# A change to a kernel

A Trainium2 kernel in raw Bass. Each change is traced through the code before it is run; then its result is given, and at the end why.

## The inputs

From the reference program:

~~~python
kernel_name = 'mk_early_fusion_embed_d1_tok_img768_r4_8785c7'
~~~

The reference program's inputs, by name, type and shape:

~~~text
x: float32 [64, 3, 224, 224]
x_txt: int32 [64, 77]
L0_tok_W: float32 [192, 768]
L0_tok_b: float32 [192]
L0_tok_class_token: float32 [192]
L0_tok_pos_emb: float32 [197, 192]
L0_txt_emb: float32 [8000, 192]
L0_txt_Wq: float32 [64, 192]
L0_txt_bq: float32 [192]
L0_txt_Wk: float32 [64, 192]
L0_txt_bk: float32 [192]
L0_txt_Wv: float32 [64, 192]
L0_txt_bv: float32 [192]
L0_txt_Wf: float32 [192, 192]
L0_txt_bf: float32 [192]
L0_txt_g1: float32 [192]
L0_txt_b1: float32 [192]
L0_txt_g2: float32 [192]
L0_txt_b2: float32 [192]
L0_attn_Wq: float32 [192, 256]
L0_attn_Wk: float32 [192, 256]
L0_attn_Wv: float32 [192, 256]
L0_attn_Wo: float32 [256, 192]
L0_attn_Wg: float32 [192, 192]
L0_ffn_ln_w: float32 [192]
L0_ffn_w_router: float32 [192, 16]
L0_ffn_wi: float32 [16, 192, 768]
L0_ffn_wo: float32 [16, 768, 192]
~~~

## The kernel

This version passes the check below. Parts that the changes do not touch are left out, as marked.

~~~python
from contextlib import ExitStack
import numpy as np
import concourse.bass as bass
from concourse import mybir
F32 = mybir.dt.float32
I32 = mybir.dt.int32
BF16 = mybir.dt.bfloat16
ALU = mybir.AluOpType
ACT = mybir.ActivationFunctionType
AX = mybir.AxisListType
ds = bass.ds
BATCH = 64
TXT = 77
IMG = 196
SEQ = 1 + IMG + TXT
D = 192
D0, D1 = 128, 64
VOCAB = 8000
PATCH = 768
KP = PATCH // 128
TH = 12
# ... lines 22 to 30 stand in the diff
LN_EPS = 1e-5
C_OFF = (0, 99, 197)
C_LEN = (99, 98, 77)
CH = 99
NC_ = 3
PADT = C_OFF[2] + CH
KD = D // 96
AH, AD = 4, 64
DIM = AH * AD
AT0, AT1, AT2 = 0, SEQ, SEQ + (SEQ - C_OFF[1])
ATW = AT2 + C_LEN[2]
EXP = 16
# ... lines 43 to 51 left out
class Chain:
    def __init__(self, engine, sem):
        self.engine, self.sem, self.base, self.n = engine, sem, 0, 0
    def step(self, instruction):
        instruction.then_inc(self.sem, 1)
        self.n += 1
    def settle(self):
        self.engine.wait_ge(self.sem, self.base + self.n)
    def enter(self, offset):
        self.outer, self.base, self.n = (self.base + self.n, self.base + self.n + offset, 0)
# ... lines 62 to 64 left out
        self.base, self.n = self.start + per_turn * turns, 0
class Scope:
    def __init__(self, nc, ctx, prefix):
        self.nc, self.ctx, self.prefix = nc, ctx, prefix
    def sb(self, name, shape, dt=F32):
        return self.ctx.enter_context(self.nc.sbuf_tensor(f"{self.prefix}_{name}", shape, dt))
    def ps(self, name, shape, dt=F32):
        return self.ctx.enter_context(self.nc.psum_tensor(f"{self.prefix}_{name}", shape, dt))
    def sem(self, name):
        return self.ctx.enter_context(self.nc.semaphore(f"{self.prefix}_{name}"))
def text_phase(nc, io, txt, ident, sems):
    with ExitStack() as ctx:
        S = Scope(nc, ctx, "t")
        S.sem = lambda name: sems.sem(f"t_{name}")
        h = S.sb("h", [128, 2, BATCH * TXT])
        ids = S.sb("ids", [TXT, BATCH], I32)
# ... lines 81 to 104 stand in the diff
        rstd = S.sb("rstd", [128, 2])
        minus_half = S.sb("minus_half", [128, 2])
        shift = S.sb("shift", [128, 2])
        aff1 = S.sb("aff1", [128, 2, 2])
        aff2 = S.sb("aff2", [128, 2, 2])
        tb = S.sb("tb", [128, 2, 2, FCOL])
# ... lines 111 to 141 stand in the diff
            sp.dma_start(pos[:], io["pos"]).then_inc(loaded, 16)
            sp.dma_start(wqk[:], io["wqk"]).then_inc(loaded, 16)
            sp.dma_start(wv[:], io["wv"]).then_inc(loaded, 16)
# ... lines 145 to 228 stand in the diff
                        q = 2 * j + par
                        act.wait_ge(u_ready, layer * FSTEPS + q + 1)
                        act.activation(tb[:, par, 0, :], h[:, 0, ds(q * FCOL, FCOL)], ACT.Identity,
                                       scale=aff1[:, 0, 0:1], bias=aff1[:, 1, 0:1])
                        act.activation(tb[0:D1, par, 1, :], h[0:D1, 1, ds(q * FCOL, FCOL)], ACT.Identity,
                                       scale=aff1[0:D1, 0, 1:2], bias=aff1[0:D1, 1, 1:2]).then_inc(t_ready, 1)
            act.wait_ge(aff2_ready, LAYERS + 1)
            with act.Fori(0, BATCH // 2) as j:
                for par in range(2):
                    b = 2 * j + par
                    act.wait_ge(y_stored, b + 1)
                    act.activation(tb[:, par, 0, 0:TXT], h[:, 0, cols(b)], ACT.Identity,
                                   scale=aff2[:, 0, 0:1], bias=aff2[:, 1, 0:1])
                    act.activation(tb[0:D1, par, 1, 0:TXT], h[0:D1, 1, cols(b)], ACT.Identity,
                                   scale=aff2[0:D1, 0, 1:2], bias=aff2[0:D1, 1, 1:2]).then_inc(y_ready, 1)
# ... lines 244 to 319 stand in the diff
                        lo, hi = tb[:, par, 0, :], tb[0:D1, par, 1, :]
                        pe.matmul(ps_s[:, par, 0:FCOL], wf[:, 0, 0:D0], lo, start=True, stop=False)
                        pe.matmul(ps_s[:, par, 0:FCOL], wf[0:D1, 1, 0:D0], hi, start=False, stop=True)
                        pe.matmul(ps_s[0:D1, 2 + par, 0:FCOL], wf[:, 0, D0:D], lo, start=True, stop=False)
                        pe.matmul(ps_s[0:D1, 2 + par, 0:FCOL], wf[0:D1, 1, D0:D], hi, start=False, stop=True).then_inc(f_ready, 1)
            with pe.Fori(0, BATCH // 2) as j:
                for par in range(2):
                    pe.wait_ge(y_ready, 2 * j + par + 1)
                    pe.transpose(ps_s[0:TXT, par, 0:D0], tb[:, par, 0, 0:TXT], ident[:])
                    pe.transpose(ps_s[0:TXT, par, D0:D], tb[0:D1, par, 1, 0:TXT], ident[0:D1, 0:D1]).then_inc(y_turned, 1)
        @block.vector
# ... lines 331 to 337 stand in the diff
            ch.step(dve.tensor_scalar(ids_low[:], ids[:], 0.0, float(VOCAB), ALU.is_lt, ALU.mult))
            ch.settle()
            ch.step(dve.tensor_tensor(ids_wrapped[:], ids[:], ids_low[:], ALU.add))
            ch.settle()
            dve.tensor_scalar(ids_ok[:], ids_wrapped[:], 0.0, float(VOCAB - 1), ALU.max, ALU.min).then_inc(ids_ready, 1)
            dve.memset(aff2[:, 0, :], 1.0)
            ch.step(dve.memset(aff2[:, 1, :], 0.0))
            ch.step(dve.memset(mv[:], 1.0))
            ch.settle()
# ... lines 347 to 393 stand in the diff
                ch.settle()
                dve.tensor_scalar(var_eps[:], mv[:, :, 1], BN_EPS, None, ALU.add).then_inc(var_ready, 1)
                dve.wait_ge(rstd_ready, n)
                ch.step(dve.tensor_tensor(aff[:, 0, :], vecs[:, which, :], rstd[:], ALU.mult))
                ch.settle()
# ... lines 399 to 424 stand in the diff
                with dve.Fori(0, FSTEPS // 2) as j:
                    for par in range(2):
                        q = 2 * j + par
                        ch.base, ch.n = base + done + q, 0
                        dve.wait_ge(f_ready, layer * FSTEPS + q + 1)
                        dve.scalar_tensor_tensor(out=h[:, 0, ds(q * FCOL, FCOL)], in0=ps_s[:, par, 0:FCOL], scalar=vecs[:, 0, 0:1],
                                                 in1=tb[:, par, 0, :], op0=ALU.add, op1=ALU.add)
                        ch.step(dve.scalar_tensor_tensor(out=h[0:D1, 1, ds(q * FCOL, FCOL)], in0=ps_s[0:D1, 2 + par, 0:FCOL],
                                                         scalar=vecs[0:D1, 0, 1:2], in1=tb[0:D1, par, 1, :], op0=ALU.add, op1=ALU.add))
                        ch.settle()
                        dve.bn_stats(out=stats[:, 0, ds(q, 1), :], in_=h[:, 0, ds(q * FCOL, FCOL)])
                        dve.bn_stats(out=stats[0:D1, 1, ds(q, 1), :], in_=h[0:D1, 1, ds(q * FCOL, FCOL)]).then_inc(u_ready, 1)
                ch.base, ch.n = base, done + FSTEPS
                dve.wait_ge(u_ready, (layer + 1) * FSTEPS + 2)
                dve.sem_inc(passed_dve, 1)
# ... lines 440 to 442 left out
            with dve.Fori(0, BATCH // 2) as j:
                for par in range(2):
                    b = 2 * j + par
                    dve.wait_ge(y_turned, b + 1)
                    dve.tensor_copy(txt[:, ds(b, 1), :], ps_s[0:TXT, par, 0:D]).then_inc(y_stored, 1)
def carry(engine, sem):
    engine.sem_inc(sem, 1)
def fusion_phase(nc, io, out, txt, ident, rows_dram, table_dram, run, sems):
    with ExitStack() as ctx:
        S = Scope(nc, ctx, "f")
        S.sem = lambda name: sems.sem(f"f_{name}")
# ... lines 454 to 456 left out
        bias = S.sb("bias", [CH, 2, D])
        wq = S.sb("wq", [96, KD, DIM])
        wk = S.sb("wk", [96, KD, DIM])
        wv = S.sb("wv", [96, KD, DIM])
# ... lines 461 to 466 left out
        ones = S.sb("ones", [CH, CH], BF16)
        rank = S.sb("rank", [CH, NC_, EXP])
        minus_half = S.sb("minus_half", [CH, NC_])
# ... lines 470 to 494 left out
        eq, less, ex = (S.sb(n, [CH, NC_, EXP]) for n in ("eq", "less", "ex"))
        esum = S.sb("esum", [CH, NC_])
        ranked = S.sb("ranked", [CH, NC_, EXP])
        first = S.sb("first", [CH, NC_])
# ... lines 499 to 505 left out
        loaded, made, filled = S.sem("loaded"), S.sem("made"), S.sem("filled")
        xk_in = [S.sem("xk_in0"), S.sem("xk_in1")]
        rows_out = [S.sem("rows_out0"), S.sem("rows_out1")]
        slots_out = [S.sem("slots_out0"), S.sem("slots_out1")]
        (tok_done, h_ready, text_ready, var1, rstd1, ln1, xT_turned, xT_lo, xT_hi, qk_done, qk_read, fm,
         vg_done, vg_ready, at_done, masked, num_done, o_ready, oT_turned, oT_ready, oT_high, y_done, h2_ready,
         var2, rstd2, rms_ready, l_ready, normed, base_ready, nT_turned, nT_ready, lg_done, ex_in, ex_ready,
         rp_ready, hot_ready, cum_done, slots_ready, ob_ready, pool_chain, chain, passed_dve, passed_pool) = (S.sem(n) for n in (
# ... lines 514 to 518 left out
        LOADS = 12
        MADE = 13
        def turns(engine, turn):
            for i in range(4):
                turn(i, i, i >= 0, i >= 1, i >= 2, i >= 3)
            with engine.Fori(0, BATCH // 4 - 1) as j:
                for k in range(4):
                    turn(4 * j + 4 + k, k, True, True, True, True)
            for i in range(BATCH, BATCH + 3):
                turn(i, i % 4, False, i - 1 < BATCH, i - 2 < BATCH, True)
        passed_sp = S.sem("passed_sp")
# ... lines 530 to 532 left out
        def _(sp):
            sp.dma_start(wt[:], io["w_tok"]).then_inc(loaded, 16)
            sp.dma_start(posb[:], io["pos_emb"]).then_inc(loaded, 16)
            sp.dma_start(bias[:], io["tok_bias"]).then_inc(loaded, 16)
            for t, n in ((wq, "a_wq"), (wk, "a_wk"), (wv, "a_wv"), (wg, "a_wg")):
                sp.dma_start(t[:], io[n].rearrange("(k p) n -> p k n", p=96)).then_inc(loaded, 16)
            sp.dma_start(wo[:], io["a_wo"].rearrange("(k p) n -> p k n", p=128)).then_inc(loaded, 16)
            sp.dma_start(wr[:], io["w_router"].rearrange("(k p) n -> p k n", p=96)).then_inc(loaded, 16)
            sp.dma_start(lnw[:], io["ln_w"].partition_broadcast(CH)).then_inc(loaded, 16)
            sp.dma_start(mask[:], io["mask"]).then_inc(loaded, 16)
            sp.dma_start(rank[:], io["rank"]).then_inc(loaded, 16)
            sp.wait_ge(made, MADE)
            sp.dma_start(table_dram.rearrange("(p n) o -> p (n o)", p=128), pad_ids[:]).then_inc(filled, 16)
            def load_patches(b, p2):
                sp.wait_ge(tok_done, b + 1)
                carry(sp, passed_sp)
                sp.dma_start(xk[:, p2, :, :].rearrange("p k t -> p (k t)"),
                             io["patches"][ds(b, 1), :, :].rearrange("b p n -> (b p) n")).then_inc(xk_in[p2], 16)
            def store_rows(b, q):
                sp.wait_ge(ob_ready, b + 1)
                carry(sp, passed_sp)
                for n in range(NC_):
                    rows = slice(0, C_LEN[n])
                    sp.dma_start(rows_v[ds(b, 1), C_OFF[n]:C_OFF[n] + C_LEN[n], :].rearrange("b t n -> (b t) n"),
                                 rt[rows, q, n, :]).then_inc(rows_out[q], 16)
                    sp.dma_start(out[ds(b, 1), C_OFF[n]:C_OFF[n] + C_LEN[n], :].rearrange("b t n -> (b t) n"),
                                 ob[rows, q, n, :]).then_inc(rows_out[q], 16)
# ... lines 560 to 573 left out
        def _(pool):
# ... lines 575 to 580 left out
            pool.memset(minus_half[:], -0.5).then_inc(made, 1)
            pool.memset(ones[:], 1.0).then_inc(made, 1)
            pool.iota(tid[:], [[CH, NC_]], base=0, channel_multiplier=1, allow_small_or_imprecise_dtypes=True).then_inc(made, 1)
            pool.wait_ge(made, MADE)
            pool.wait_ge(loaded, 16 * LOADS)
            pool.wait_ge(filled, 16)
            ch = Chain(pool, pool_chain)
            def turn(i, p4, a, b1, b2, c):
                p2 = p4 % 2
                if a:
                    if not isinstance(i, int) or i >= 4:
                        pool.wait_ge(l_ready, i - 3)
                    pool.tensor_copy(h[0:TXT, p4, 2, :], txt[:, ds(i, 1), :].rearrange("p b n -> p (b n)")).then_inc(text_ready, 1)
                if c:
                    pool.wait_ge(var2, i - 2)
                    pool.tensor_tensor(rs2[:], ve2[:], minus_half[:], ALU.pow).then_inc(rstd2, 1)
                    pool.wait_ge(rstd2, i - 2)
                    ch.step(pool.tensor_tensor(ms1[:], mv2[:, :, 1], rs2[:], ALU.mult))
                    ch.settle()
                    ch.step(pool.tensor_tensor(ms2[:], ms1[:], rs2[:], ALU.mult))
                    ch.settle()
                    carry(pool, passed_pool)
                    ch.step(pool.tensor_scalar(ms3[:], ms2[:], 1e-6, None, ALU.add))
                    ch.settle()
                    pool.tensor_tensor(rms[:], ms3[:], minus_half[:], ALU.pow).then_inc(rms_ready, 1)
                if a:
                    pool.wait_ge(var1, i + 1)
                    pool.tensor_tensor(rs1[:], ve1[:], minus_half[:], ALU.pow).then_inc(rstd1, 1)
                if c:
                    q = 1 - p2
                    pool.wait_ge(normed, i - 2)
                    pool.tensor_tensor(rt[:, q, :, D:2 * D], h[:, (p4 + 1) % 4, :, :], ln2[:], ALU.add).then_inc(base_ready, 1)
                    pool.wait_ge(rp_ready, i - 2)
                    carry(pool, passed_pool)
                    for n in range(NC_):
                        mm = pool.tensor_scalar(ob[:, q, n, :], rt[:, q, n, 0:D], rt[:, q, n, 2 * D:2 * D + 1], None, ALU.mult)
                    ch.step(mm)
                    ch.settle()
                    pool.tensor_tensor(ob[:, q, :, :], ob[:, q, :, :], rt[:, q, :, D:2 * D], ALU.add).then_inc(ob_ready, 1)
                    pool.wait_ge(slots_ready, i - 1)
                    carry(pool, passed_pool)
                    for n in range(NC_):
                        rows = slice(0, C_LEN[n])
                        pool.indirect_dma_start(
                            out=table_dram, out_offset=bass.IndirectOffsetOnAxis(ap=slot[rows, q, n:n + 1], axis=0),
                            in_=tid_i[rows, q, n:n + 1], in_offset=None,
                            bounds_check=EXP * REGION - 1, oob_is_err=False).then_inc(slots_out[q], 16)
# ... lines 628 to 630 left out
            done = ch.n
# ... lines 632 to 642 left out
        def _(act):
            act.wait_ge(made, MADE)
            def turn(i, p4, a, b1, b2, c):
                p2 = p4 % 2
                if b1:
                    q = 1 - p2
                    for n in range(4):
                        act.wait_ge(qk_done, 4 * (i - 1) + n + 1)
                        act.wait_ge(fm, 4 * (i - 1) + n + 1)
                        act.activation(e_sb[:, n, :], B[3 + n][:, 0:SEQ], ACT.Exp)
                        act.activation(r_sb[:, n, :], B[3 + n][:, 0:SEQ], ACT.Relu).then_inc(qk_read, 1)
                if c:
                    act.wait_ge(nT_turned, i - 2)
                    act.activation(nT[:, 0, 0:SEQ], B[1][0:96, 0:SEQ], ACT.Copy)
                    act.activation(nT[:, 1, 0:SEQ], B[2][0:96, 0:SEQ], ACT.Copy).then_inc(nT_ready, 1)
                if b1:
                    act.wait_ge(vg_done, 4 * (i - 1) + 1)
                    act.activation(va[:, q, 0:2, :, 0:AD], B[3][0:CH, :].rearrange("p (c h e) -> p c h e", c=2, h=AH), ACT.Copy)
                    act.wait_ge(vg_done, 4 * (i - 1) + 2)
                    act.activation(va[:, q, 2, :, 0:AD], B[4][0:CH, 0:DIM].rearrange("p (h e) -> p h e", h=AH), ACT.Copy)
                    act.wait_ge(vg_done, 4 * (i - 1) + 3)
                    act.activation(th[:, q, 0:2, :], B[5][0:CH, 0:2 * D].rearrange("p (c n) -> p c n", c=2), ACT.Tanh, scale=0.5)
                    act.wait_ge(vg_done, 4 * (i - 1) + 4)
                    act.activation(th[:, q, 2, :], B[6][0:CH, 0:D], ACT.Tanh, scale=0.5).then_inc(vg_ready, 1)
                if c:
                    act.wait_ge(ex_in, i - 2)
                    act.activation(ex[:], less[:], ACT.Exp).then_inc(ex_ready, 1)
                if a:
                    act.wait_ge(xT_turned, i + 1)
                    act.activation(xT[:, p2, 0, 0:SEQ], B[1][0:96, 0:SEQ], ACT.Copy).then_inc(xT_lo, 1)
                if b2:
                    act.wait_ge(oT_turned, i - 1)
                    act.activation(oT[:, 0, 0:SEQ], B[1][:, 0:SEQ], ACT.Copy).then_inc(oT_ready, 1)
            turns(act, turn)
        @block.tensor
        def _(pe):
# ... lines 679 to 689 left out
            def turned(source):
# ... lines 691 to 762 left out
            def turn(i, p4, a, b1, b2, c):
# ... lines 764 to 813 left out
        def _(dve):
# ... lines 815 to 828 left out
            def turn(i, p4, a, b1, b2, c):
# ... lines 830 to 880 left out
                if b2:
                    for n in range(8):
                        hh, part = 2 * (n // 4) + n % 2, (n % 4) // 2
# ... lines 884 to 959 left out
            done = ch.n
# ... lines 961 to 969 left out
def moe_phase(nc, io, out, ident, rows_dram, table_dram, run, sems):
    with ExitStack() as ctx:
        S = Scope(nc, ctx, "m")
        S.sem = lambda name: sems.sem(f"m_{name}")
# ... lines 974 to 992 left out
        g = S.sb("rows", [TILE, N3, ROW])
# ... lines 994 to 1002 left out
        loaded, small, made, tiles_ready = S.sem("loaded"), S.sem("small"), S.sem("made"), S.sem("tiles_ready")
# ... lines 1004 to 1033 left out
        def _(pool):
# ... lines 1035 to 1037 left out
            def gather(t, j, p):
# ... lines 1039 to 1044 left out
                pool.indirect_dma_start(
                    out=g[:, p, :], out_offset=None, in_=rows_dram,
                    in_offset=bass.IndirectOffsetOnAxis(ap=ids_g[:, p:p + 1], axis=0),
# ... lines 1048 to 1075 left out
        def _(act):
# ... lines 1077 to 1083 left out
            def x_copy(t):
# ... lines 1085 to 1087 left out
                act.activation(xr[D1:128, 1, :], ps_x[0:D1, TILE:2 * TILE], ACT.Copy).then_inc(x_ready, 1)
            act.sem_inc(x_ready, 1)
# ... lines 1090 to 1100 left out
        def _(pe):
            pe.wait_ge(loaded, 48)
            pe.wait_ge(tiles_ready, 1)
            def turn_x(t, j, p):
# ... lines 1105 to 1107 left out
                pe.transpose(ps_x[0:D1, TILE:2 * TILE], g[:, p, D0:D], ident[:]).then_inc(x_turned, 1)
# ... lines 1109 to 1153 left out
        def _(dve):
            ch = Chain(dve, chain)
            dve.sem_inc(y_ready, 3)
# ... lines 1157 to 1188 left out
            dve.sem_inc(tiles_ready, 1)
# ... lines 1190 to 1195 left out
            def finish(t, j, p):
# ... lines 1197 to 1199 left out
                dve.scalar_tensor_tensor(out=ob[:, p, :], in0=ps_y[:, 0:D], scalar=g[:, p, 2 * D:2 * D + 1], in1=g[:, p, D:2 * D],
                                         op0=ALU.mult, op1=ALU.add).then_inc(y_ready, 1)
# ... lines 1202 to 1220 left out
def build(nc, io, out):
    with ExitStack() as ctx:
        S = Scope(nc, ctx, "g")
        rows_dram = nc.dram_tensor("token_rows", [BATCH * SEQ, ROW], F32, kind="Internal").ap()
        table_dram = nc.dram_tensor("expert_table", [TABLE, 1], I32, kind="Internal").ap()
        ident = S.sb("ident", [128, 128])
        run = S.sb("run", [CH, EXP])
        made = S.sem("made")
        with nc.Block() as block:
            @block.gpsimd
            def _(pool):
                pool.memset(ident[:], 0.0).then_inc(made, 1)
# ... lines 1233 to 1241 left out
def layout(inputs):
# ... lines 1243 to 1246 left out
    r["emb"] = a["L0_txt_emb"]
    p, i = np.meshgrid(np.arange(TXT), np.arange(D // 2))
    pe = np.zeros((TXT, D), f)
    pe[:, ::2] = np.sin(p / 2500 ** (2 * i / D)).T
    pe[:, 1::2] = np.cos(p / 2500 ** (2 * i / D)).T
    pos = np.zeros((128, 2, TXT), f)
    pos[:, 0] = pe.T[0:D0]
    pos[0:D1, 1] = pe.T[D0:D]
    r["pos"] = pos
    wqk = np.zeros((SLICE + 1, 2, 3, 4, 32), f)
    for s, n in enumerate("qk"):
# ... lines 1258 to 1275 stand in the diff
    patches[:, :, :, 1:1 + IMG] = x.transpose(0, 2, 1, 3)
    r["patches"] = patches.reshape(BATCH, 128, KP * 2 * CH)
    r["w_tok"] = a["L0_tok_W"].T.reshape(KP, 128, D).transpose(1, 0, 2)
    pe = np.zeros((2 * CH, D), f)
    pe[0:1 + IMG] = a["L0_tok_pos_emb"]
    r["pos_emb"] = pe.reshape(2, CH, D).transpose(1, 0, 2)
    tb = np.zeros((2 * CH, D), f)
    tb[0] = a["L0_tok_class_token"]
    tb[1:1 + IMG] = a["L0_tok_b"]
    r["tok_bias"] = tb.reshape(2, CH, D).transpose(1, 0, 2)
    for n in ("Wq", "Wk", "Wv", "Wo", "Wg"):
# ... lines 1287 to 1299 left out
def kernel(**inputs):
# ... lines 1301 to 1304 left out
    io = {k: nc.dram_tensor(f"in_{k}", v.shape, mybir.dt.from_np(v.dtype), kind="ExternalInput").ap()
# ... lines 1306 to 1310 left out
~~~

## The check

Each version is built for the chip and then run in the instruction-level simulator with its race detector on. The run must end, and the outputs must be finite and agree with the reference within bounds. A version can fail by a data race, a semaphore race, a deadlock, NaN or inf, wrong values, a read of memory that it has not written, or a refusal by the build. The simulator fills memory that was never written with NaN and refuses most reads of bytes that still belong to an earlier tile.

## Change 1, to the kernel above

~~~diff
--- before.py
+++ after.py
@@ -22,9 +22,8 @@
 HD = D // TH
 SLICE = D // 3
 LAYERS = 2
-HS = TH * TXT
-HHALF = HS // 2
-VA = TH * (HD + 1)
+HHALF = TH * TXT // 2
+GATHERS = 4
 FCOL = 4 * TXT
 FSTEPS = BATCH // 4
 BN_EPS = 1e-5
@@ -81,24 +80,22 @@
         ids_low = S.sb("ids_low", [TXT, BATCH])
         ids_wrapped = S.sb("ids_wrapped", [TXT, BATCH])
         ids_ok = S.sb("ids_ok", [TXT, BATCH], I32)
-        ids_now = S.sb("ids_now", [TXT, 2], I32)
-        rows = S.sb("rows", [TXT, 2, D])
+        ids_now = S.sb("ids_now", [TXT, 2, GATHERS], I32)
+        rows = S.sb("rows", [TXT, 2, GATHERS, D])
         pos = S.sb("pos", [128, 2, TXT])
         wqk = S.sb("wqk", [SLICE + 1, 2, 3, 128])
-        wv = S.sb("wv", [SLICE + 1, VA])
+        wv = S.sb("wv", [SLICE + 1, D])
         wf = S.sb("wf", [128, 2, D])
         vecs = S.sb("vecs", [128, 5, 2])
-        hs = S.sb("hs", [SLICE + 1, 3, TXT])
-        q_sb = S.sb("q", [128, 2, 3, TXT])
-        k_sb = S.sb("k", [128, 2, 3, TXT])
-        v_sb = S.sb("v", [TXT, 2, VA])
+        hs = S.sb("hs", [SLICE + 1, 2, 3, 2 * TXT])
+        q_sb = S.sb("q", [128, 2, 3, 2 * TXT])
+        k_sb = S.sb("k", [128, 2, 3, 2 * TXT])
+        v_sb = S.sb("v", [TXT, 4, 2 * D])
         top = S.sb("top", [TXT, 4, 3])
-        less = S.sb("less", [TXT, 4, 3, TXT])
-        probs = S.sb("probs", [TXT, 4, 3, TXT])
+        rsum = S.sb("rsum", [TXT, 2, 4, 3])
+        rinv = S.sb("rinv", [TXT, 2, 4, 3])
+        probs = S.sb("probs", [TXT, 2, 4, 3, TXT])
         pt = S.sb("pt", [TXT, TH, TXT])
-        rsum = S.sb("rsum", [TXT, TH])
-        o_sb = S.sb("o", [TXT, TH, HD])
-        ot = S.sb("ot", [128, 2, TXT])
         stats = S.sb("stats", [128, 2, BATCH, 6])
         mv = S.sb("mv", [128, 2, 2])
         var_eps = S.sb("var_eps", [128, 2])
@@ -111,31 +108,40 @@
         ps_s = S.ps("scores", [128, 4, 512])
         ps_pt = S.ps("probsT", [128, 2, 512])
         ps_qk = S.ps("qk", [128, 512])
-        ps_vo = S.ps("vo", [128, 512])
-        q_ps = ps_qk[:, 0:3 * TXT]
-        k_ps = ps_qk[:, 3 * TXT:6 * TXT]
-        v_ps = ps_vo[0:TXT, 0:VA]
-        o_ps = ps_vo[0:TXT, 256:256 + VA].rearrange("p (h e) -> p h e", h=TH)
-        ot_ps = ps_pt[:, 0, 0:2 * TXT].rearrange("p (c t) -> p c t", c=2)
+        ps_o = S.ps("mixed", [128, 512])
+        v_ps = ps_s[0:TXT, 3, 3 * TXT:3 * TXT + D]
+        o_ps = ps_o[:, 0:2 * TXT].rearrange("p (c t) -> p c t", c=2)
         loaded, const_ready = S.sem("loaded"), S.sem("const_ready")
         ids_ready, ids_copied = S.sem("ids_ready"), S.sem("ids_copied")
         gathered = [S.sem("gathered0"), S.sem("gathered1")]
-        rows_turned, embedded = S.sem("rows_turned"), S.sem("embedded")
+        rows_turned, embedded, v_cleared = S.sem("rows_turned"), S.sem("embedded"), S.sem("v_cleared")
         aff1_ready, aff2_ready = S.sem("aff1_ready"), S.sem("aff2_ready")
         var_ready, rstd_ready = S.sem("var_ready"), S.sem("rstd_ready")
-        staged, qk_projected, v_projected = S.sem("staged"), S.sem("qk_projected"), S.sem("v_projected")
-        qk_ready, v_ready = S.sem("qk_ready"), S.sem("v_ready")
-        scored, shifted, probs_ready = S.sem("scored"), S.sem("shifted"), S.sem("probs_ready")
-        turned, pt_low, pt_high = S.sem("turned"), S.sem("pt_low"), S.sem("pt_high")
-        mixed, normed, o_turned = S.sem("mixed"), S.sem("normed"), S.sem("o_turned")
-        ot_ready, z_ready = S.sem("ot_ready"), S.sem("z_ready")
+        base_low, base_high = S.sem("base_low"), S.sem("base_high")
+        staged, projected, projection_read = S.sem("staged"), S.sem("projected"), S.sem("projection_read")
+        v_projected, v_read = S.sem("v_projected"), S.sem("v_read")
+        inverted = S.sem("inverted")
+        scored, topped, exp_done, normed = S.sem("scored"), S.sem("topped"), S.sem("exp_done"), S.sem("normed")
+        turned, pt_ready, mixed, added, z_ready = (S.sem("turned"), S.sem("pt_ready"), S.sem("mixed"), S.sem("added"),
+                                                   S.sem("z_ready"))
         t_ready, f_ready, u_ready = S.sem("t_ready"), S.sem("f_ready"), S.sem("u_ready")
         y_ready, y_turned, y_stored = S.sem("y_ready"), S.sem("y_turned"), S.sem("y_stored")
         dve_chain, passed_dve, passed_pool = S.sem("dve_chain"), S.sem("passed_dve"), S.sem("passed_pool")
         def cols(b):
             return ds(b * TXT, TXT)
+        def turns(engine, n0, pair0, turn):
+            for b in range(4):
+                turn(n0 + b, b, pair0 + b // 2, b)
+            with engine.Fori(0, BATCH // 4 - 2) as j:
+                for k in range(4):
+                    turn(n0 + 4 * j + 4 + k, 4 * j + 4 + k, pair0 + 2 * j + 2 + k // 2, k)
+            for b in range(BATCH - 4, BATCH):
+                turn(n0 + b, b, pair0 + b // 2, b % 4)
+        def within(b, ahead):
+            return not isinstance(b, int) or b + ahead < BATCH
+        PAIRS = BATCH // 2
         block = ctx.enter_context(nc.Block())
-        LOADS = 8
+        LOADS = 9
         @block.sync
         def _(sp):
             sp.dma_start(ids[:], io["ids"]).then_inc(loaded, 16)
@@ -145,84 +151,88 @@
             sp.dma_start(wf[:, 0, :], io["Wf"][0:D0, :]).then_inc(loaded, 16)
             sp.dma_start(wf[0:D1, 1, :], io["Wf"][D0:D, :]).then_inc(loaded, 16)
             sp.dma_start(vecs[:], io["vecs"]).then_inc(loaded, 16)
-            sp.dma_start(hs[SLICE:SLICE + 1, :, :], io["ones"]).then_inc(loaded, 16)
+            for par in range(2):
+                sp.dma_start(hs[SLICE:SLICE + 1, par, :, :], io["ones"]).then_inc(loaded, 16)
         @block.gpsimd
         def _(pool):
             pool.memset(minus_half[:], -0.5).then_inc(const_ready, 1)
             pool.wait_ge(const_ready, 1)
-            pool.wait_ge(ids_ready, 1)
-            with pool.Fori(0, BATCH // 2) as j:
+            with pool.Fori(0, BATCH // (2 * GATHERS)) as j:
                 for par in range(2):
-                    pool.wait_ge(rows_turned, 2 * j + par + 1)
-                    pool.tensor_copy(ids_now[:, par:par + 1], ids_ok[:, ds(2 * j + par, 1)]).then_inc(ids_copied, 1)
+                    b = 2 * GATHERS * j + par * GATHERS
+                    pool.wait_ge(rows_turned, b + GATHERS)
+                    pool.tensor_copy(ids_now[:, par, :], ids_ok[:, ds(b, GATHERS)]).then_inc(ids_copied, 1)
                     pool.wait_ge(ids_copied, 2 * j + par + 1)
                     pool.sem_inc(passed_pool, 1)
-                    pool.indirect_dma_start(
-                        out=rows[:, par, :], out_offset=None, in_=io["emb"],
-                        in_offset=bass.IndirectOffsetOnAxis(ap=ids_now[:, par:par + 1], axis=0),
-                    ).then_inc(gathered[par], 16)
-            for n in range(2 * LAYERS):
-                pool.wait_ge(var_ready, n + 1)
-                pool.tensor_tensor(rstd[:], var_eps[:], minus_half[:], ALU.pow).then_inc(rstd_ready, 1)
+                    for g in range(GATHERS):
+                        pool.indirect_dma_start(
+                            out=rows[:, par, g, :], out_offset=None, in_=io["emb"],
+                            in_offset=bass.IndirectOffsetOnAxis(ap=ids_now[:, par, g:g + 1], axis=0),
+                        ).then_inc(gathered[par], 16)
+            def stage(pair, first_batch, par):
+                c = ds(first_batch * TXT, 2 * TXT)
+                pool.tensor_copy(hs[0:SLICE, par, 0, :], h[0:SLICE, 0, c])
+                pool.tensor_copy(hs[0:SLICE, par, 1, :], h[SLICE:D0, 0, c])
+                pool.tensor_copy(hs[0:SLICE, par, 2, :], h[0:D1, 1, c]).then_inc(staged, 1)
+            def turn(n, b, pair, p4):
+                if p4 % 2 and within(b, 4):
+                    pool.wait_ge(v_projected, n + 1)
+                    carry(pool, passed_pool)
+                    stage(pair + 2, b + 3, p4 // 2)
+                for r in range(4):
+                    pool.wait_ge(inverted, 4 * n + r + 1)
+                    pool.tensor_tensor(probs[:, p4 % 2, r, :, :], probs[:, p4 % 2, r, :, :],
+                                       rinv[:, p4 % 2, r, :].unsqueeze(2).to_broadcast([TXT, 3, TXT]),
+                                       ALU.mult).then_inc(normed, 1)
+            with pool.Fori(0, LAYERS) as layer:
+                pool.wait_ge(base_low, layer + 1)
+                pool.wait_ge(base_high, layer + 1)
+                carry(pool, passed_pool)
+                stage(layer * PAIRS, 0, 0)
+                stage(layer * PAIRS + 1, 2, 1)
+                turns(pool, layer * BATCH, layer * PAIRS, turn)
+                for k in range(2):
+                    pool.wait_ge(var_ready, 2 * layer + k + 1)
+                    pool.tensor_tensor(rstd[:], var_eps[:], minus_half[:], ALU.pow).then_inc(rstd_ready, 1)
         @block.scalar
         def _(act):
             act.wait_ge(loaded, 16 * LOADS)
-            def stage(n, b, layer):
-                act.activation(hs[0:SLICE, 0, :], h[0:SLICE, 0, cols(b)], ACT.Identity,
-                               scale=aff2[0:SLICE, 0, 0:1], bias=aff2[0:SLICE, 1, 0:1])
-                act.activation(hs[0:SLICE, 1, :], h[SLICE:D0, 0, cols(b)], ACT.Identity,
-                               scale=aff2[SLICE:D0, 0, 0:1], bias=aff2[SLICE:D0, 1, 0:1])
-                act.activation(hs[0:SLICE, 2, :], h[0:D1, 1, cols(b)], ACT.Identity,
-                               scale=aff2[0:D1, 0, 1:2], bias=aff2[0:D1, 1, 1:2]).then_inc(staged, 1)
-            def qk_relu(n, par):
-                act.wait_ge(qk_projected, n + 1)
-                act.activation(q_sb[:, par, :, :], q_ps.rearrange("p (c t) -> p c t", c=3), ACT.Relu)
-                act.activation(k_sb[:, par, :, :], k_ps.rearrange("p (c t) -> p c t", c=3), ACT.Relu).then_inc(qk_ready, 1)
+            def turn(n, b, pair, p4):
+                par = p4 % 2
+                for r in range(4):
+                    act.wait_ge(topped, 4 * n + r + 1)
+                    for c in range(3):
+                        e = act.activation(probs[:, par, r, c, :], ps_s[0:TXT, r, c * TXT:(c + 1) * TXT], ACT.Exp,
+                                           bias=top[:, r, c:c + 1], accum_out=rsum[:, par, r, c:c + 1])
+                    e.then_inc(exp_done, 1)
+                if within(b, 1):
+                    v_relu(n + 1, (p4 + 1) % 4)
+                if within(b, 2):
+                    (k_relu if par else q_relu)(pair + 1, (p4 // 2 + 1) % 2)
+            def q_relu(pair, par):
+                act.wait_ge(projected, 2 * pair + 1)
+                act.activation(q_sb[:, par, :, :], ps_qk[:, 0:6 * TXT].rearrange("p (c t) -> p c t", c=3), ACT.Relu,
+                               scale=float(D) ** -0.5).then_inc(projection_read, 1)
+            def k_relu(pair, par):
+                act.wait_ge(projected, 2 * pair + 2)
+                act.activation(k_sb[:, par, :, :], ps_qk[:, 0:6 * TXT].rearrange("p (c t) -> p c t", c=3),
+                               ACT.Relu).then_inc(projection_read, 1)
             def v_relu(n, par):
                 act.wait_ge(v_projected, n + 1)
-                act.activation(v_sb[:, par, :], v_ps, ACT.Relu).then_inc(v_ready, 1)
-            def pt_copy(n):
-                act.wait_ge(turned, n + 1)
-                act.activation(pt[:, 0:TH // 2, :], ps_pt[0:TXT, 0, 0:HHALF].rearrange("p (h t) -> p h t", h=TH // 2),
-                               ACT.Copy).then_inc(pt_low, 1)
-            def exps(n):
-                act.wait_ge(shifted, n + 1)
-                act.activation(probs[:], less[:], ACT.Exp, scale=float(D) ** -0.5).then_inc(probs_ready, 1)
-            def ot_add(n):
-                act.wait_ge(o_turned, n + 1)
-                act.wait_ge(z_ready, n + 1)
-                act.activation(ot[:, 0, :], ot_ps[:, 0, :], ACT.Identity, bias=aff2[:, 1, 0:1])
-                act.activation(ot[0:D1, 1, :], ot_ps[0:D1, 1, :], ACT.Identity, bias=aff2[0:D1, 1, 1:2]).then_inc(ot_ready, 1)
-            def turn(n, b, par, first=False, stage_next=True, project_next=True):
-                if not first:
-                    pt_copy(n - 1)
-                if project_next:
-                    qk_relu(n + 1, 1 - par)
-                exps(n)
-                if not first:
-                    ot_add(n - 1)
-                if project_next:
-                    v_relu(n + 1, 1 - par)
-                if stage_next:
-                    stage(n + 2, b + 2, None)
-            act.sem_inc(ot_ready, 1)
+                v4 = v_ps.rearrange("p (g two d) -> p g two d", two=2, d=HD)
+                to = v_sb[:, par, :].rearrange("p (g w) -> p g w", w=4 * HD)
+                act.activation(to[:, :, 0:HD], v4[:, :, 0, :], ACT.Relu)
+                act.activation(to[:, :, 3 * HD:4 * HD], v4[:, :, 1, :], ACT.Relu).then_inc(v_read, 1)
+            act.wait_ge(v_cleared, 1)
             with act.Fori(0, LAYERS) as layer:
-                n0 = layer * BATCH
+                n0, pair0 = layer * BATCH, layer * PAIRS
                 act.wait_ge(aff2_ready, layer + 1)
-                stage(n0, 0, layer)
-                qk_relu(n0, 0)
+                act.activation(h[:, 0, :], h[:, 0, :], ACT.Identity, scale=aff2[:, 0, 0:1],
+                               bias=aff2[:, 1, 0:1]).then_inc(base_low, 1)
+                q_relu(pair0, 0)
+                k_relu(pair0, 0)
                 v_relu(n0, 0)
-                stage(n0 + 1, 1, layer)
-                turn(n0, 0, 0, first=True)
-                with act.Fori(0, BATCH // 2 - 2) as j:
-                    for k in range(2):
-                        b = 2 * j + 1 + k
-                        turn(n0 + b, b, (1 + k) % 2)
-                turn(n0 + BATCH - 3, BATCH - 3, 1)
-                turn(n0 + BATCH - 2, BATCH - 2, 0, stage_next=False)
-                turn(n0 + BATCH - 1, BATCH - 1, 1, stage_next=False, project_next=False)
-                pt_copy(n0 + BATCH - 1)
-                ot_add(n0 + BATCH - 1)
+                turns(act, n0, pair0, turn)
                 act.wait_ge(aff1_ready, layer + 1)
                 with act.Fori(0, FSTEPS // 2) as j:
                     for par in range(2):
@@ -244,76 +254,73 @@
         @block.tensor
         def _(pe):
             pe.wait_ge(loaded, 16 * LOADS)
-            pe.sem_inc(rows_turned, 2)
-            with pe.Fori(0, BATCH // 2) as j:
+            pe.sem_inc(rows_turned, 2 * GATHERS)
+            with pe.Fori(0, BATCH // (2 * GATHERS)) as j:
                 for par in range(2):
-                    pe.wait_ge(gathered[par], 16 * j + 16)
-                    pe.wait_ge(embedded, 2 * j + par + 1)
-                    pe.transpose(ps_s[:, par, 0:TXT], rows[:, par, 0:D0], ident[0:TXT, 0:TXT])
-                    pe.transpose(ps_s[0:D1, par, TXT:2 * TXT], rows[:, par, D0:D], ident[0:TXT, 0:TXT]).then_inc(rows_turned, 1)
-            def project_qk(n):
-                pe.wait_ge(staged, n + 1)
-                for s, out in ((0, q_ps), (1, k_ps)):
+                    pe.wait_ge(gathered[par], GATHERS * (16 * j + 16))
+                    for g in range(GATHERS):
+                        pe.wait_ge(embedded, 2 * GATHERS * j + par * GATHERS + g + 1)
+                        pe.transpose(ps_s[:, g % 2, 0:TXT], rows[:, par, g, 0:D0], ident[0:TXT, 0:TXT])
+                        pe.transpose(ps_s[0:D1, g % 2, TXT:2 * TXT], rows[:, par, g, D0:D], ident[0:TXT, 0:TXT]).then_inc(rows_turned, 1)
+            def project(pair, par, which):
+                pe.wait_ge(staged, pair + 1)
+                for c in range(3):
+                    mm = pe.matmul(ps_qk[:, 2 * c * TXT:2 * (c + 1) * TXT], wqk[:, which, c, :], hs[:, par, which, :],
+                                   start=True, stop=True)
+                mm.then_inc(projected, 1)
+            def project_v(par, k):
+                pe.matmul(v_ps, hs[:, par, 2, k * TXT:(k + 1) * TXT], wv[:], start=True, stop=True).then_inc(v_projected, 1)
+            def scores(n, p4, r):
+                g, t = slice(32 * r, 32 * r + 32), slice((p4 % 2) * TXT, (p4 % 2 + 1) * TXT)
+                for c in range(3):
+                    mm = pe.matmul(ps_s[0:TXT, r, c * TXT:(c + 1) * TXT], q_sb[g, p4 // 2, c, t], k_sb[g, p4 // 2, c, t],
+                                   start=True, stop=True)
+                mm.then_inc(scored, 1)
+            def turn_probs(n, p4):
+                for r in range(4):
+                    pe.wait_ge(normed, 4 * n + r + 1)
                     for c in range(3):
-                        mm = pe.matmul(out[:, c * TXT:(c + 1) * TXT], wqk[:, s, c, :], hs[:, s, :], start=True, stop=True)
-                mm.then_inc(qk_projected, 1)
-            def project_v():
-                pe.matmul(v_ps, hs[:, 2, :], wv[:], start=True, stop=True).then_inc(v_projected, 1)
-            def scores(n, par):
-                pe.wait_ge(qk_ready, n + 1)
-                for c in range(3):
-                    for r in range(4):
-                        g = slice(32 * r, 32 * r + 32)
-                        mm = pe.matmul(ps_s[0:TXT, r, c * TXT:(c + 1) * TXT],
-                                       q_sb[g, par, c, :], k_sb[g, par, c, :], start=True, stop=True)
-                mm.then_inc(scored, 1)
-            def turn_probs(n):
-                pe.wait_ge(probs_ready, n + 1)
-                pe.wait_ge(ot_ready, n + 1)
-                for hh in range(TH):
-                    a, c = divmod(hh, 6)
-                    mm = pe.transpose(ps_pt[0:TXT, a, c * TXT:(c + 1) * TXT], probs[:, hh % 4, hh // 4, :], ident[0:TXT, 0:TXT])
-                mm.then_inc(turned, 1)
-            def mix(n, par, v_next):
-                pe.wait_ge(pt_low, n + 1)
-                pe.wait_ge(pt_high, n + 1)
-                pe.wait_ge(v_ready, n + 1 + v_next)
-                for hh in range(TH):
-                    mm = pe.matmul(o_ps[:, hh, :], pt[:, hh, :], v_sb[:, par, hh * (HD + 1):(hh + 1) * (HD + 1)],
-                                   start=True, stop=True)
+                        hh = 3 * (r % 2) + c
+                        mm = pe.transpose(ps_pt[0:TXT, r // 2, hh * TXT:(hh + 1) * TXT], probs[:, p4 % 2, r, c, :], ident[0:TXT, 0:TXT])
+                    if r % 2:
+                        mm.then_inc(turned, 1)
+            def mix(n, p4):
+                pe.wait_ge(added, n + 1)
+                for half in range(2):
+                    pe.wait_ge(pt_ready, 2 * n + half + 1)
+                    for c in range(3):
+                        g = 2 * c + half
+                        for k in range(2):
+                            mm = pe.matmul(o_ps[32 * (g % 4):32 * (g % 4) + 32, g // 4, :],
+                                           v_sb[:, p4, 32 * (2 * g + k):32 * (2 * g + k) + 32],
+                                           pt[:, 6 * half + 3 * k + c, :], start=(k == 0), stop=(k == 1))
                 mm.then_inc(mixed, 1)
-            def turn_out(n):
-                pe.wait_ge(normed, n + 1)
-                o = o_sb[:].rearrange("p h e -> p (h e)")
-                pe.transpose(ot_ps[:, 0, :], o[:, 0:D0], ident[0:TXT, 0:TXT])
-                pe.transpose(ot_ps[0:D1, 1, :], o[:, D0:D], ident[0:TXT, 0:TXT]).then_inc(o_turned, 1)
-            def turn(n, par, first=False, project_next=True):
-                if not first:
-                    turn_probs(n - 1)
-                scores(n, par)
-                if project_next:
-                    project_qk(n + 1)
-                if first:
-                    pe.wait_ge(v_ready, n + 1)
-                else:
-                    mix(n - 1, 1 - par, 1)
-                    turn_out(n - 1)
-                if project_next:
-                    project_v()
+            def turn(n, b, pair, p4):
+                pe.wait_ge(projection_read, 2 * pair + 2)
+                for r in range(3):
+                    pe.wait_ge(exp_done, 4 * n + r + 1)
+                    scores(n, p4, r)
+                pe.wait_ge(exp_done, 4 * n + 4)
+                pe.wait_ge(v_read, n + 1)
+                if within(b, 1):
+                    project_v(((p4 + 1) // 2) % 2, (p4 + 1) % 2)
+                scores(n, p4, 3)
+                if p4 or not isinstance(b, int) or b:
+                    turn_probs(n - 1, (p4 + 3) % 4)
+                if within(b, 2):
+                    pe.wait_ge(projection_read, 2 * pair + 2 + p4 % 2)
+                    project(pair + 1, (p4 // 2 + 1) % 2, p4 % 2)
+                if p4 or not isinstance(b, int) or b:
+                    mix(n - 1, (p4 + 3) % 4)
             with pe.Fori(0, LAYERS) as layer:
-                n0 = layer * BATCH
-                project_qk(n0)
-                project_v()
-                turn(n0, 0, first=True)
-                with pe.Fori(0, BATCH // 2 - 2) as j:
-                    for k in range(2):
-                        turn(n0 + 2 * j + 1 + k, (1 + k) % 2)
-                turn(n0 + BATCH - 3, 1)
-                turn(n0 + BATCH - 2, 0)
-                turn(n0 + BATCH - 1, 1, project_next=False)
-                turn_probs(n0 + BATCH - 1)
-                mix(n0 + BATCH - 1, 1, 0)
-                turn_out(n0 + BATCH - 1)
+                n0, pair0 = layer * BATCH, layer * PAIRS
+                project(pair0, 0, 0)
+                pe.wait_ge(projection_read, 2 * pair0 + 1)
+                project(pair0, 0, 1)
+                project_v(0, 0)
+                turns(pe, n0, pair0, turn)
+                turn_probs(n0 + BATCH - 1, 3)
+                mix(n0 + BATCH - 1, 3)
                 with pe.Fori(0, FSTEPS // 2) as j:
                     for par in range(2):
                         pe.wait_ge(t_ready, layer * FSTEPS + 2 * j + par + 1)
@@ -331,7 +338,9 @@
         def _(dve):
             ch = Chain(dve, dve_chain)
             dve.sem_inc(embedded, 2)
-            dve.sem_inc(z_ready, 1)
+            dve.sem_inc(added, 1)
+            dve.sem_inc(exp_done, 4)
+            dve.memset(v_sb[:], 0.0).then_inc(v_cleared, 1)
             dve.sem_inc(u_ready, 2)
             dve.sem_inc(y_stored, 2)
             dve.wait_ge(loaded, 16 * LOADS)
@@ -347,47 +356,40 @@
             with dve.Fori(0, BATCH // 2) as j:
                 for par in range(2):
                     b = 2 * j + par
-                    dve.wait_ge(rows_turned, b + 3)
+                    dve.wait_ge(rows_turned, b + 2 * GATHERS + 1)
                     dve.scalar_tensor_tensor(out=h[:, 0, cols(b)], in0=ps_s[:, par, 0:TXT], scalar=2.0,
                                              in1=pos[:, 0, :], op0=ALU.mult, op1=ALU.add)
                     dve.scalar_tensor_tensor(out=h[0:D1, 1, cols(b)], in0=ps_s[0:D1, par, TXT:2 * TXT], scalar=2.0,
                                              in1=pos[0:D1, 1, :], op0=ALU.mult, op1=ALU.add).then_inc(embedded, 1)
             dve.wait_ge(embedded, BATCH + 2)
             dve.sem_inc(aff2_ready, 1)
-            def soften(n, par, first=False):
-                dve.wait_ge(scored, n + 1)
-                s = ps_s[0:TXT, :, 0:3 * TXT].rearrange("p r (c t) -> p r c t", c=3)
-                ch.step(dve.tensor_reduce(out=top[:], in_=s, axis=AX.X, op=ALU.max))
-                ch.settle()
-                if not first:
-                    dve.wait_ge(probs_ready, n)
-                dve.tensor_tensor(less[:], s, top[:].unsqueeze(3).to_broadcast([TXT, 4, 3, TXT]),
-                                  ALU.subtract).then_inc(shifted, 1)
-            def pt_copy(n):
-                dve.wait_ge(turned, n + 1)
-                dve.tensor_copy(pt[:, TH // 2:TH, :], ps_pt[0:TXT, 1, 0:HHALF].rearrange("p (h t) -> p h t", h=TH // 2)).then_inc(pt_high, 1)
-            def norm(n):
+            def turn(n, b, pair, p4):
+                for r in range(4):
+                    dve.wait_ge(scored, 4 * n + r + 1)
+                    dve.tensor_reduce(out=top[:, r, :], in_=ps_s[0:TXT, r, 0:3 * TXT].rearrange("p (c t) -> p c t", c=3),
+                                      axis=AX.X, op=ALU.max, negate=True).then_inc(topped, 1)
+                invert(n, p4 % 2, 0)
+                if p4 or not isinstance(b, int) or b:
+                    copy_probs(n - 1)
+                invert(n, p4 % 2, 2)
+                if p4 or not isinstance(b, int) or b:
+                    add_mixed(n - 1, b - 1)
+            def invert(n, par, first):
+                for r in range(first, first + 2):
+                    dve.wait_ge(exp_done, 4 * n + r + 5)
+                    dve.reciprocal(rinv[:, par, r, :], rsum[:, par, r, :]).then_inc(inverted, 1)
+            def copy_probs(n):
+                for half in range(2):
+                    dve.wait_ge(turned, 2 * n + half + 1)
+                    dve.tensor_copy(pt[:, 6 * half:6 * half + 6, :],
+                                    ps_pt[0:TXT, half, 0:HHALF].rearrange("p (h t) -> p h t", h=TH // 2)).then_inc(pt_ready, 1)
+            def add_mixed(n, b):
                 dve.wait_ge(mixed, n + 1)
-                ch.step(dve.reciprocal(rsum[:], o_ps[:, :, HD]))
-                ch.settle()
-                dve.tensor_tensor(o_sb[:], o_ps[:, :, 0:HD], rsum[:].unsqueeze(2).to_broadcast([TXT, TH, HD]),
-                                  ALU.mult).then_inc(normed, 1)
-            def residual(n, b):
-                dve.wait_ge(ot_ready, n + 2)
-                dve.scalar_tensor_tensor(out=h[:, 0, cols(b)], in0=h[:, 0, cols(b)], scalar=aff2[:, 0, 0:1],
-                                         in1=ot[:, 0, :], op0=ALU.mult, op1=ALU.add)
-                ch.step(dve.scalar_tensor_tensor(out=h[0:D1, 1, cols(b)], in0=h[0:D1, 1, cols(b)], scalar=aff2[0:D1, 0, 1:2],
-                                                 in1=ot[0:D1, 1, :], op0=ALU.mult, op1=ALU.add))
-                ch.settle()
+                dve.tensor_tensor(h[:, 0, cols(b)], h[:, 0, cols(b)], o_ps[:, 0, :], ALU.add)
+                dve.tensor_tensor(h[0:D1, 1, cols(b)], h[0:D1, 1, cols(b)], o_ps[0:D1, 1, :], ALU.add).then_inc(added, 1)
+                dve.wait_ge(added, n + 2)
                 dve.bn_stats(out=stats[:, 0, ds(b, 1), :], in_=h[:, 0, cols(b)])
                 dve.bn_stats(out=stats[0:D1, 1, ds(b, 1), :], in_=h[0:D1, 1, cols(b)]).then_inc(z_ready, 1)
-            def turn(n, b, par, first=False):
-                if not first:
-                    pt_copy(n - 1)
-                soften(n, par, first)
-                if not first:
-                    norm(n - 1)
-                    residual(n - 1, b - 1)
             def affine(aff, count, which, n, ready):
                 dve.bn_aggr(out=mv[:, 0, :], in_=stats[:, 0, 0:count, :].rearrange("p n s -> p (n s)"))
                 ch.step(dve.bn_aggr(out=mv[0:D1, 1, :], in_=stats[0:D1, 1, 0:count, :].rearrange("p n s -> p (n s)")))
@@ -399,26 +401,18 @@
                 ch.step(dve.tensor_tensor(shift[:], mv[:, :, 0], aff[:, 0, :], ALU.mult))
                 ch.settle()
                 dve.tensor_tensor(aff[:, 1, :], vecs[:, which + 1, :], shift[:], ALU.subtract).then_inc(ready, 1)
-            TURN_CHAIN, LAYER_CHAIN = 3, 3 * (BATCH + 0) + FSTEPS + 6
+            LAYER_CHAIN = FSTEPS + 6
             with dve.Fori(0, LAYERS) as layer:
                 ch.enter(layer * LAYER_CHAIN)
                 start, base = ch.start, ch.base
                 n0 = layer * BATCH
-                turn(n0, 0, 0, first=True)
-                done = ch.n
-                with dve.Fori(0, BATCH // 2 - 2) as j:
-                    for k in range(2):
-                        ch.base, ch.n = base + done + (2 * j + k) * TURN_CHAIN, 0
-                        b = 2 * j + 1 + k
-                        turn(n0 + b, b, (1 + k) % 2)
-                        assert ch.n == TURN_CHAIN
-                ch.base, ch.n = base, done + (BATCH - 4) * TURN_CHAIN
-                for b in range(BATCH - 3, BATCH):
-                    turn(n0 + b, b, b % 2)
-                pt_copy(n0 + BATCH - 1)
-                norm(n0 + BATCH - 1)
-                residual(n0 + BATCH - 1, BATCH - 1)
-                dve.wait_ge(z_ready, n0 + BATCH + 1)
+                dve.wait_ge(aff2_ready, layer + 1)
+                dve.tensor_scalar(h[0:D1, 1, :], h[0:D1, 1, :], aff2[0:D1, 0, 1:2], aff2[0:D1, 1, 1:2],
+                                  ALU.mult, ALU.add).then_inc(base_high, 1)
+                turns(dve, n0, layer * PAIRS, turn)
+                copy_probs(n0 + BATCH - 1)
+                add_mixed(n0 + BATCH - 1, BATCH - 1)
+                dve.wait_ge(z_ready, n0 + BATCH)
                 dve.sem_inc(passed_dve, 1)
                 affine(aff1, BATCH, 1, 2 * layer + 1, aff1_ready)
                 done = ch.n
@@ -1258,18 +1252,14 @@
         wqk[0:SLICE, s, :, :, 0:HD] = a[f"L0_txt_W{n}"].reshape(SLICE, 3, 4, HD)
         wqk[SLICE, s, :, :, 0:HD] = a[f"L0_txt_b{n}"].reshape(3, 4, HD)
     r["wqk"] = wqk.reshape(SLICE + 1, 2, 3, 128)
-    wv = np.zeros((SLICE + 1, TH, HD + 1), f)
-    wv[0:SLICE, :, 0:HD] = a["L0_txt_Wv"].reshape(SLICE, TH, HD)
-    wv[SLICE, :, 0:HD] = a["L0_txt_bv"].reshape(TH, HD)
-    wv[SLICE, :, HD] = 1.0
-    r["wv"] = wv.reshape(SLICE + 1, VA)
+    r["wv"] = np.concatenate([a["L0_txt_Wv"], a["L0_txt_bv"][None]], axis=0)
     r["Wf"] = a["L0_txt_Wf"]
     vecs = np.zeros((128, 5, 2), f)
     for n, name in enumerate(("bf", "g1", "b1", "g2", "b2")):
         vecs[:, n, 0] = a[f"L0_txt_{name}"][0:D0]
         vecs[0:D1, n, 1] = a[f"L0_txt_{name}"][D0:D]
     r["vecs"] = vecs
-    r["ones"] = np.ones((1, 3, TXT), f)
+    r["ones"] = np.ones((1, 3, 2 * TXT), f)
     G, P = 14, 16
     x = a["x"].reshape(BATCH, 3, G, P, G, P).transpose(0, 1, 3, 5, 2, 4).reshape(BATCH, KP, 128, IMG)
     patches = np.zeros((BATCH, 128, KP, 2 * CH), f)
~~~

### Trace

1. The hunks in order.
 - Constants: `HS` and `VA` go, and `GATHERS = 4` arrives.
 - SBUF: `ids_now`, `rows`, `hs`, `q`, `k`, `v` and `probs` grow, `rinv` is new, and `less`, `o_sb` and `ot` go.
 - PSUM: `ps_vo` becomes `ps_o`, and `v_ps` moves into bank 3 of `ps_s`. Semaphores are renamed, and `turns` and `within` are new.
 - Sync: the ones row is loaded twice and `LOADS` becomes 9.
 - Pool: `pool.wait_ge(ids_ready, 1)` goes, gathers come in fours, and Pool now stages `hs` and normalises `probs`.
 - Scalar: exp with `accum_out`, relus, and an in-place affine over `h`.
 - Tensor: gather turns of four, paired projections, and mixing into `ps_o` by quadrants.
 - Vector: max per bank, reciprocal, `pt` copies and the residual add.
 - Layout: `wv` and `ones` are reshaped.

2. PSUM space. `ps_s` takes 4 banks, `ps_pt` 2, `ps_qk` 1 and `ps_o` 1, which makes 8 of 8. `v_ps` is columns 231 to 422 of bank 3, and the projection fills 6 x 77 = 462 of 512 columns. Each fits in its bank.

3. Loads. There are nine transfers: ids, pos, wqk, wv, two for wf, vecs and two for ones. 16 x 9 = 144 agrees with `LOADS = 9`. This closes.

4. Gather prologue, on the slots. PE runs `pe.sem_inc(rows_turned, 2 * GATHERS)`, so the value starts at 8. At j=0 Pool waits for 4 (par 0) and for 8 (par 1), and both are met by that increment alone. At j=1, par 0, b=8 and the wait is for 12, which means 4 real turns, so group 0 has left `rows[:, 0]`. At j=7, par 1, b=60 and the wait is for 64, so 56 rows are turned and group 13 is finished. PE waits for `gathered[par]` at 64(j+1), which is four transfers of 16. The slots close.

5. Gather prologue, on the ids. Is `ids_ok` written before `pool.tensor_copy(ids_now[:, par, :], ids_ok[:, ds(b, GATHERS)])` reads it? Its writer is Vector: `dve.tensor_scalar(ids_ok[:], ids_wrapped[:], ...).then_inc(ids_ready, 1)`. That comes after `dve.wait_ge(loaded, 16 * LOADS)` and after two earlier instructions, each with a settle. The diff deletes the only Pool wait on `ids_ready`, and no printed line adds another.

6. Could another chain carry that order? Pool's waits before the first copy are `const_ready`, which Pool itself increments, and `rows_turned >= 4`. The latter is met by PE's `sem_inc`, which follows only `pe.wait_ge(loaded, 16 * LOADS)`. Vector's completion of `ids_ok` is nowhere in that chain. `embedded` is also no help, since Vector raises it by 2 at the top, before the ids are computed, and PE does not wait on it before its own `sem_inc`. Both copies at j=0 (b=0 and b=4) are therefore unordered with the Vector write. The first copy ordered after it is at b=8, because that one needs rows embedded by Vector. The Trainium skill's architecture page states that the engines run independently and synchronise only through semaphores, so the suspicion stands.

7. Timing of that pair. PE and Vector are released by the same `loaded` value of 144. PE needs one increment, and Pool then starts its copy. Vector still has a tensor_scalar, a settle, a tensor_tensor, a settle and the writing tensor_scalar to run. The Pool read very probably comes first, so it picks up unwritten int32 bits, which then serve as gather indices into `io["emb"]`. The Vector write to the same bytes follows shortly, while a gather needs about 1 µs to its first byte.

8. Bank 3 sharing. Can Scalar read `v_ps` while PE writes the scores of r=3? In turn n PE issues `project_v` for n+1 and then `scores(n, p4, 3)`. Scalar reaches `v_relu(n + 1, ...)` only after `act.wait_ge(topped, 4 * n + r + 1)` with r=3, and that follows the completed scores. The next write to bank 3 waits for `v_read` and `exp_done`. This closes.

9. Mixing. g = 2c + half gives heads 2g+k = 4c + 2·half + k. The transposes place r = 2·half+k, c at index 6·half + 3k + c, and `mix` reads that index. `start=(k == 0)` clears one quadrant's bits, and each pair k=0,1 finishes before the next group in that quadrant (g=0 before g=4). Padding columns of `v_sb` are zeroed, and `act.wait_ge(v_cleared, 1)` orders the memset. This closes.

10. `probs` has two slots. Scalar writes slot n%2 after `topped` for n, hence after `scored` for n, hence after PE's transposes of n-2 in turn n-1, since matmuls complete in order. Pool normalises after `inverted`, which follows `exp_done` at 4n+r+5, the 4 being Vector's early increment. This closes.

11. `hs` staging. At odd b with pair p, Pool waits for `v_projected` at n+1 and stages pair p+2 from batch b+3. At b=1 that is batches 4 and 5 into slot 0, and at b=59 it is 62 and 63 into slot 1. The pair's q and k projections come earlier in PE order. The columns differ from those Vector is adding to. This closes.

12. `added` starts at 1, and `mix(n)` waits for n+1, which is the add of n-1, so `ps_o` is free. The statistics wait for n+2. `z_ready` lost its seed, and its wait fell from n0+BATCH+1 to n0+BATCH accordingly. `LAYER_CHAIN = FSTEPS + 6` matches the loss of all chain steps in the turns. This closes.

13. Weighing. One fault is found: the deleted `ids_ready` wait leaves Pool's first two reads of `ids_ok` unordered with Vector's write, on every schedule. The likely consequence is garbage indices, an out-of-bounds gather or wrong rows, but that comes after the unordered pair itself. With the race detector on, the first failure forecast is a data race on `ids_ok`. A stop at the bad gather is the second possibility.

Verdict before the run: it fails with a data race (chance of passing: 4 in 100).

### Result

The version read memory that it had not written, or went out of bounds.

~~~text
RuntimeError: Attempt to read data for sbuf tensor t_ids_ok (id: 13) accessed memory that's uninitialized
~~~

## Trying a fix

Step 5 found this fault: the message's t_ids_ok is `ids_ok`, read uninitialized by Pool's copy before Vector's write, because the only `ids_ready` wait was deleted. Restoring that wait ahead of the gather loop covers the unordered copies at b=0 and b=4.

~~~diff
--- before.py
+++ after.py
@@ -158,4 +158,5 @@
             pool.memset(minus_half[:], -0.5).then_inc(const_ready, 1)
             pool.wait_ge(const_ready, 1)
+            pool.wait_ge(ids_ready, 1)
             with pool.Fori(0, BATCH // (2 * GATHERS)) as j:
                 for par in range(2):
~~~

Vector raises `ids_ready` on the instruction that writes `ids_ok`, and its earlier waits need nothing from Pool, so the wait orders every copy and closes no cycle. No space or count changes. The remaining risk is a second fault behind the early stop, in staging, bank 3 sharing or the quadrant mixing; their counts recount cleanly, so a pass is likely. Chance of passing: 84 in 100.

The patched version failed with a data race.

~~~text
RaceCondition: Serialization hazard (Pool instruction with Q7 core 0 reading SBUF partitions 64-79 then Pool instruction with Q7 core 4 reading SBUF partitions 64-79): the earlier instruction is Pool instruction #93 and engine Pool is only synchronized with Pool instructions through #91 when the current instruction issues; two Q7 cores both reading, or both writing, the same 16 SBUF partitions at the same time can corrupt data and hang the Pool engine (seen on trn2 hardware). Make the Pool engine wait for the earlier instruction's completion before it issues the current one.
Earlier instruction:
I-160 :  PL TensorCopy out=[dt.float32@t_hs_set+616:[[924, 64], [1, 154]]] in=[dt.float32@t_h_set+630938:[[9856, 64], [1, 154]]] 
Current instruction:
[cut]
~~~

### A second try, on top of the first

The first fault is gone; this hidden one now shows. Earlier #93 copies `h[SLICE:D0, 0, c]`: offset 630938 = 64 x 9856 + 154, the second copy of `stage(layer * PAIRS + 1, 2, 1)`. Its core 0 reads partitions 64-79. The current instruction is cut; it is likely turn 0's `normed` tensor_tensor, whose core 4 reads 64-76 of `probs`. `inverted` reaches back only to the first stage, ending at #91. The change moved staging to Pool. Pool must wait for `staged` after each stage. The reverse order has the same slip: `v_projected` at n + 1 comes from turn n-1, before `turn_probs(n - 1)` in turn n, so normalisations of n-1 may still run. A wait for `normed` at 4n, all earlier ones, closes it.

~~~diff
--- before.py
+++ after.py
@@ -176,6 +176,8 @@
                 pool.tensor_copy(hs[0:SLICE, par, 1, :], h[SLICE:D0, 0, c])
                 pool.tensor_copy(hs[0:SLICE, par, 2, :], h[0:D1, 1, c]).then_inc(staged, 1)
+                pool.wait_ge(staged, pair + 1)
             def turn(n, b, pair, p4):
                 if p4 % 2 and within(b, 4):
+                    pool.wait_ge(normed, 4 * n)
                     pool.wait_ge(v_projected, n + 1)
                     carry(pool, passed_pool)
~~~

Both waits count only Pool's own earlier increments: stage number pair gives `staged` = pair + 1, and `normed` stands at 4n on entry to turn n, in both layers. Neither can deadlock or depend on another engine. They order the shifted copy against the 77-partition instructions on both sides. The 128-partition `rstd` instructions of one layer are already ordered ahead of the next layer's staging by `base_low`. Another hidden fault downstream remains the main risk. Chance of passing: 78 in 100.

The patched version passed the check.

The run confirms both repairs together: the read fault and the Pool hazard are gone in the check. The patched version was not run on a chip. It is a cure: each order comes from completed work. It gives up the overlap of Pool's staging with its normalising, while staging and normalisation stay on Pool. The wait on `normed` closes a second order that no message showed, and neither new wait was tested alone.

## Why change 1 failed

The rule for the first fault is the check's own: a Pool copy's read of SBUF that was never written stops the run. Before the change, `pool.wait_ge(ids_ready, 1)` stood in front of Pool's copies, and the completed write of `ids_ok` raised it.

The second rule comes from the second message: two Q7 cores must not both read, or both write, the same 16 partitions at once. Cores are counted from the operand's start partition, so `h[SLICE:D0, 0, c]` gives partitions 64-79 to core 0, while an instruction that starts at partition 0 and covers 77 gives 64-76 of them to core 4. The message cuts the later instruction; by the printed code, the first Pool instruction after that stage that uses core 4 is turn 0's multiply into `probs`. Before the change Scalar staged `hs` and no printed Pool line normalised `probs`, so this pair did not exist.

A chip could be harmed too (not run): the architecture page makes semaphores the only order between engines, so the first gathers could use stale bits as row indices. The second hazard is real on trn2 as well.

The trace in hindsight. Steps 5 to 7 found the first fault, and step 7 even said "so it picks up unwritten int32 bits". Step 13 went wrong: "the first failure forecast is a data race on `ids_ok`". By step 7's own order Pool's copy very probably runs before Vector's write, so an uninitialised read was the nearer forecast. Step 13's second choice, "a stop at the bad gather", passed over the copy itself, which precedes the gather.

Step 13's "One fault is found" was wrong too. Step 11 closed staging on slots, PE order and columns, and step 10 closed normalising on slots and `inverted`. Neither asked which Q7 core touches which partitions, although `h[SLICE:D0, 0, c]` starts at partition 64 beside Pool instructions that start at 0. The GPSIMD page of the Trainium skill says that consecutive Pool instructions are no barrier between cores. The second run showed this fault, and the patched version passed with waits on `staged` and `normed`.

To carry over. When a change deletes a cross-engine wait in front of a buffer's first read, work out whether the reader runs before the only writer. If it does, and the check refuses that read, as it refused this Pool copy's of SBUF, forecast an uninitialised read rather than a race. When work moves to Pool, also compare the start partitions of Pool instructions that no wait on the earlier one's completion separates, because program order does not keep two Q7 cores off the same 16 partitions.
